# A change to a kernel

A Trainium2 kernel in raw Bass. Each change is traced through the code before it is run; then its result is given, and at the end why.

## The inputs

From the reference program:

~~~python
kernel_name = 'mk_adj_resnorm_d2_adj_r2_8bfd2a'
~~~

The reference program's inputs, by name, type and shape:

~~~text
x: float32 [2048, 128]
adj: float32 [2048, 2048]
L0_gnn_gat_W: float32 [3, 128, 128]
L0_gnn_gat_a: float32 [3, 256, 1]
L0_gnn_edge_Wih: float32 [384, 128]
L0_gnn_edge_Whh: float32 [384, 128]
L0_gnn_edge_bih: float32 [384]
L0_gnn_edge_bhh: float32 [384]
L0_gnn_node_Wih: float32 [384, 128]
L0_gnn_node_Whh: float32 [384, 128]
L0_gnn_node_bih: float32 [384]
L0_gnn_node_bhh: float32 [384]
L1_gnn_W: float32 [128, 128]
L1_gnn_b: float32 [128]
~~~

## The kernel

This version passes the check below. Parts that the changes do not touch are left out, as marked.

~~~python
from contextlib import ExitStack
import concourse.bass as bass
import numpy as np
from concourse import mybir
P = 128
N = 2048
HEADS = 3
NB = N // P
RING = 4
SLOTS = 2 * RING
BANK = 512
NC = N // BANK
TPC = BANK // P
BPG = N // BANK
STEPS = HEADS * TPC
ASLOT = 2
# ... lines 17 to 21 left out
ESLOT = 4
STRIP = 32
BIG = 1e30
ALPHA = 0.2
EPS = 1e-5
LEVELS = 10
STEP = 128.0
# ... lines 29 to 47 left out
def use(c, name):
    return c * len(ORDER) + ORDER.index(name)
# ... lines 50 to 53 left out
EDGE_CHUNKS = [1, 2, 3, 0]
EDGE_BANKS = {"R": 3, "H": 4, "I": 5, "Z": 6}
EDGE_OPS = 5
COLUMN_BANK = 5
EXTREME_BANK = 6
LEVEL_BANK = 7
# ... lines 60 to 87 stand in the diff
    return CELL_USES.index((c, name))
# ... lines 89 to 106 left out
def build(nc, t):
    with ExitStack() as ctx:
        def sb(name, shape, dt=F32):
            return ctx.enter_context(nc.sbuf_tensor(name, shape, dt))
        def sem(name):
            return ctx.enter_context(nc.semaphore(name))
        ring = sb("ring", [P, SLOTS, N])
        x_nat = sb("x_nat", [P, NB, P])
        xT = sb("xT", [P, N])
# ... lines 116 to 120 left out
        ident = sb("ident", [P, P])
# ... lines 122 to 126 left out
        bih = sb("bih", [P, 2, 3])
# ... lines 128 to 134 stand in the diff
        levels = sb("levels", [P, LEVELS])
        level_sel = sb("level_sel", [P, HEADS, P], BF16)
        den_sel = sb("den_sel", [P, STRIP])
# ... lines 138 to 161 left out
        total = sb("total", [P, BANK])
        x1s = sb("x1s", [P, TPC, P])
        x1T = sb("x1T", [P, BANK])
# ... lines 165 to 167 left out
        powers = sb("powers", [P, 2 * TPC])
        zero_sum = sb("zero_sum", [P, TPC])
        minus_half = sb("minus_half", [P, 2 * TPC])
        r_chunk = sb("r_chunk", [P, TPC])
        r_all = sb("r_all", [P, NB])
        def at(first, words):
            return arena[:, first:first + words]
# ... lines 175 to 191 left out
        unsat = at(12480, BANK // 2).bitcast(BF16)
# ... lines 193 to 198 stand in the diff
        x2 = at(2048, N).rearrange("p (b f) -> p b f", b=NB)
        x2n = at(4096, N).rearrange("p (b f) -> p b f", b=NB)
        shift = at(6144, NB)
        stats2 = at(6272, 6 * NB).rearrange("p (b c) -> p b c", b=NB)
        mean2, spread2, var2, rstd2 = (at(6400 + NB * k, NB) for k in range(4))
# ... lines 204 to 213 left out
        x1 = nsT[:, :].rearrange("p (b f) -> p b f", b=NB)
        gmat = supT[:, :].rearrange("p (b f) -> p b f", b=NB)
        ps = ctx.enter_context(nc.psum_tensor("ps", [P, SLOTS, BANK], F32))
        s_ps = ps[:, 6, :]
        cell = ps[:, 7, :]
        names = """x_in offdiag_in prep_in consts_in edge_in late_in load0 load1 load2 load3 load4 load5 load6 load7
# ... lines 220 to 226 stand in the diff
            minus_block minus_weight weighted block_done
# ... lines 228 to 234 stand in the diff
        block = ctx.enter_context(nc.Block())
# ... lines 236 to 248 stand in the diff
            return eng.value_load(neg_flag[0:1, 0:1], min_val=0, max_val=N * N + HEADS)
# ... lines 250 to 252 left out
        def _(sp):
# ... lines 254 to 274 left out
            for k in range(RING):
                sp.wait_ge(S["mask_mm_done"], NB - RING + k + 1)
# ... lines 277 to 287 stand in the diff
                    load(i % RING, t["adj"][i * P:(i + 1) * P, :])
# ... lines 289 to 296 left out
                def conv_block(jb):
# ... lines 298 to 302 left out
                        sp.wait_ge(S["block_done"], NB * (NC - 1) + BPG * (jb - 3 * RING + 1))
# ... lines 304 to 309 stand in the diff
                                 den_inv[STRIP * c:STRIP * c + HEADS, :]).then_inc(S["rden_stored"], 16)
                sp.wait_ge(S["rden_stored"], 16 * NC)
# ... lines 312 to 329 left out
                for jb in range(3 * RING, NB):
# ... lines 331 to 338 stand in the diff
                def load_tile(i):
                    load(i % ASLOT, t["adj"][i * P:(i + 1) * P, :])
# ... lines 341 to 399 left out
                with sp.Fori(1, NB // RING) as it:
                    for k in range(RING):
# ... lines 402 to 413 stand in the diff
# ... lines 414 to 426 left out
# ... lines 427 to 437 stand in the diff
                    pool.wait_ge(loads[RING + c], 16 * (c + 1))
# ... lines 439 to 445 stand in the diff
# ... lines 446 to 460 left out
                def keep(c):
                    pool.wait_ge(S["x1_done"], TPC * c + TPC)
                    nc.gpsimd.tensor_copy(x1[:, TPC * c:TPC * (c + 1), :], x1s[:, :, :]).then_inc(S["x1_kept"], 1)
# ... lines 464 to 477 left out
                for k in range(TPC):
                    diagonals(0, nmin_set, S["nmin_ready"], k + 1, 0, slice(k, k + 1))
                for c in range(NC):
# ... lines 481 to 487 stand in the diff
                fast()
        @block.scalar
        def _(act):
# ... lines 491 to 528 left out
# ... lines 529 to 544 stand in the diff
# ... lines 545 to 568 left out
                def cell_read(c, name):
# ... lines 570 to 575 left out
                    elif name[0] == "L":
                        h = int(name[1])
# ... lines 578 to 591 stand in the diff
# ... lines 592 to 605 left out
                for b in range(NB * NC):
# ... lines 607 to 611 left out
# ... lines 612 to 628 stand in the diff
                        act.wait_ge(S["minus_mm"], c + 1)
                        nc.scalar.activation(minus_rows[:, c * BANK:(c + 1) * BANK], ps[0:HEADS, MINUS_BANKS[c], :],
                                             ACT.Copy).then_inc(S["minus_out"], 1)
                def scale_scores(h):
                    for c in range(NC):
                        act.wait_ge(S["spread_mm"], NC * h + c + 1)
                        nc.scalar.activation(nscore[:, h, c * BANK:(c + 1) * BANK], ps[:, SPREAD_BANKS[h][c], :], ACT.Copy,
                                             scale=ALPHA).then_inc(S["scaled"], 1)
                def gate_out(c, name):
# ... lines 638 to 650 stand in the diff
                                                    ACT.Copy, scale=r_chunk[:, b:b + 1])
                    last.then_inc(S["bank_read"], 1)
# ... lines 653 to 749 left out
                for name in ORDER:
# ... lines 751 to 757 stand in the diff
                fast()
        @block.vector
        def _(dve):
            V = nc.vector
            def split(values, parts, done, count):
                for k in range(SPLIT):
                    part = parts[:, :, 1 + 6 * k:7 + 6 * k]
                    dve.wait_ge(S["u_split"], count)
                    V.tensor_copy(part, values).then_inc(S["upos_ready"], 1)
                    if k < SPLIT - 1:
                        dve.wait_ge(S["upos_ready"], done + k + 1)
                        V.tensor_tensor(values, values, part, ALU.subtract).then_inc(S["u_split"], 1)
                        count += 1
# ... lines 771 to 855 left out
            def edge_mixed(i):
# ... lines 857 to 860 left out
                dve.wait_ge(S["edge_vec"], base + 3)
                V.scalar_tensor_tensor(out=g_i[:, k, :], in0=g_z[:, k, :], scalar=1.0, in1=g_i[:, k, :], op0=ALU.add,
                                       op1=ALU.mult).then_inc(S["edge_vec"], 1)
# ... lines 864 to 878 stand in the diff
                dve.wait_ge(S["cell_vec"], base + 3)
                V.scalar_tensor_tensor(out=g_i[:, k, :], in0=g_z[:, k, :], scalar=1.0, in1=g_i[:, k, :], op0=ALU.add,
                                       op1=ALU.mult).then_inc(S["cell_vec"], 1)
                V.tensor_tensor(total[:, :], nsT[:, cols], g_h[:, k, :], ALU.add).then_inc(S["cell_vec"], 1)
                dve.wait_ge(S["cell_vec"], base + 5)
                V.scalar_tensor_tensor(out=total[:, :], in0=g_i[:, k, :], scalar=0.5, in1=total[:, :], op0=ALU.mult,
                                       op1=ALU.add).then_inc(S["cell_vec"], 1)
# ... lines 886 to 912 left out
            def variance(mean_, spread_, var_, m2a, m2b, moment, base, step, at, done):
                V.tensor_scalar(mean_, mean_, 0.5, None, ALU.mult).then_inc(S[moment], 1)
                V.scalar_tensor_tensor(out=spread_, in0=spread_, scalar=0.25, in1=spread_, op0=ALU.mult,
                                       op1=ALU.mult).then_inc(S[step], 1)
                V.tensor_tensor(var_, m2a, m2b, ALU.add).then_inc(S[step], 1)
                dve.wait_ge(S[step], at + 2)
                V.scalar_tensor_tensor(out=var_, in0=var_, scalar=1.0 / P, in1=spread_, op0=ALU.mult,
                                       op1=ALU.add).then_inc(S[step], 1)
# ... lines 921 to 966 stand in the diff
                    if b == 0:
                        dve.wait_ge(S["row_level"], HEADS)
# ... lines 969 to 987 left out
                def divide(c):
                    dve.wait_ge(S["rden_in"], 16 * (c + 1))
                    for h in range(HEADS):
# ... lines 991 to 994 left out
                        V.tensor_tensor(rden_row[:, h, :], ps[:, acc_bank(c, h), :], rden_row[:, h, :],
                                        ALU.mult).then_inc(S["acc_read"], 1)
                def invert():
                    dve.wait_ge(S["den_mm"], 1)
# ... lines 999 to 1004 stand in the diff
                V.tensor_scalar(unsat, ps[:, LEVEL_BANK, :], LIMIT, None, ALU.is_lt).then_inc(S["unsat_ready"], 1)
                dve.wait_ge(S["unsat_ready"], 1)
                V.tensor_tensor(dens, ps[:, LEVEL_BANK, :], unsat, ALU.mult).then_inc(S["dens_ready"], 1)
# ... lines 1008 to 1017 left out
                for b in range(NB * NC):
# ... lines 1019 to 1050 stand in the diff
                    dve.wait_ge(loads[rs], 16 * tile_loads(a, tile))
                    d = ring[:, rs, bass.ds(i * P, P)]
                    V.tensor_tensor(d, d, offdiag[:, :], ALU.mult).then_inc(S["prep"], 1)
# ... lines 1054 to 1157 left out
                def divide(c):
                    dve.wait_ge(S["bcast_out"], 2 * HEADS * c + 2 * HEADS)
                    for h in range(HEADS):
# ... lines 1161 to 1164 left out
                        V.tensor_tensor(g_rden_row[:, h, :], ps[:, h, :], g_rden_row[:, h, :],
# ... lines 1166 to 1181 stand in the diff
                    depths(c, 0)
# ... lines 1183 to 1213 left out
                divide(NC - 1)
# ... lines 1215 to 1221 stand in the diff
                fast()
        @block.tensor
        def _(pe):
# ... lines 1225 to 1295 left out
            pe.wait_ge(S["edge_in"], 16 * len(edge_loads))
# ... lines 1297 to 1315 stand in the diff
                    pe.wait_ge(S["terms_ready"], SPLIT)
# ... lines 1317 to 1348 left out
                def cell_use(c, name):
# ... lines 1350 to 1358 left out
                    elif name == "s":
                        for h in range(HEADS):
                            pe.wait_ge(S["acc_read"], HEADS * c + h + 1)
                            last = mm(cell, gatW[:, h, :], rden_row[:, h, :], start=h == 0, stop=h == HEADS - 1,
                                      skip_group_check=True)
# ... lines 1364 to 1380 stand in the diff
                    if jb < TAIL_CONV:
# ... lines 1382 to 1389 stand in the diff
                        last.then_inc(S["conv_done"], 1)
# ... lines 1391 to 1411 left out
                for n in range(EARLY_CONV * NC, TAIL_CONV * NC):
                    for k, name, at in TAIL_AT:
# ... lines 1414 to 1428 stand in the diff
                        if h == 2:
# ... lines 1430 to 1461 left out
                def cell_use(c, name):
                    need(pe, S["bank_read"], use(c, name))
                    if name[0] != "T":
# ... lines 1465 to 1469 left out
                        if g != "H":
                            last = mm(cell, wih[:, 1, gate], supT[:, cols], start=True, stop=g == "I")
# ... lines 1472 to 1478 stand in the diff
                        pe.wait_ge(S["x1_done"], TPC * c + TPC)
# ... lines 1480 to 1486 stand in the diff
                        product(c, j, first)
                        if j == 0 and not first:
# ... lines 1489 to 1541 left out
                for c in range(NC + 1):
                    if c < NC:
                        for jb in range(NB - LAST, NB):
                            last = mm(ps[:, c, :], gmat[:, jb, :], ring[:, jb % RING, c * BANK:(c + 1) * BANK],
# ... lines 1546 to 1552 stand in the diff
                fast()
def kernel(x, adj, L0_gnn_gat_W, L0_gnn_gat_a, L0_gnn_edge_Wih, L0_gnn_edge_Whh, L0_gnn_edge_bih, L0_gnn_edge_bhh,
# ... lines 1555 to 1557 left out
    C = np.ascontiguousarray
    adj = np.asarray(adj)
    x = np.asarray(x)
    eye = np.eye(P, dtype=np.float32)
# ... lines 1562 to 1568 left out
    den_sel = np.zeros((P, STRIP), np.float32)
    for c in range(NC):
        for h in range(HEADS):
            first = STRIP * c + LEVELS * h
            level_sel[first + 1:first + LEVELS, h, :] = -STEP
            den_sel[first:first + LEVELS, h] = 1.0
# ... lines 1575 to 1580 stand in the diff
        "node_WihT": C(np.asarray(L0_gnn_node_Wih).T), "node_WhhT": C(np.asarray(L0_gnn_node_Whh).T),
        "edge_bih": C(np.asarray(L0_gnn_edge_bih).reshape(3, P).T),
# ... lines 1583 to 1599 left out
~~~

## The check

Each version is built for the chip and then run in the instruction-level simulator with its race detector on. The run must end, and the outputs must be finite and agree with the reference within bounds. A version can fail by a data race, a semaphore race, a deadlock, NaN or inf, wrong values, a read of memory that it has not written, or a refusal by the build. The simulator fills memory that was never written with NaN and refuses most reads of bytes that still belong to an earlier tile.

## Change 1, to the kernel above

~~~diff
--- before.py
+++ after.py
@@ -60,28 +60,28 @@
 LOOKAHEAD = 2
 CELL_LAG = 2
 def cell_schedule():
-    uses = [(1, "L0", 8), (1, "L1", 9), (1, "L2", 10)]
+    uses = [(0, "W", 4), (1, "L0", 8), (1, "L1", 9), (1, "L2", 10)]
     for c in range(NC - 1):
         first = NB * (c + 1)
         if c:
-            uses.append((c - 1, "Tx1", first))
+            uses.append((c - 1, "Tproj", first))
         uses.append((c, "nH", first + 1))
-        if c:
-            uses.append((c - 1, "Tproj", first + 2))
         uses += [(c, "s", first + 3), (c, "nR", first + 5), (c, "nI", first + 6), (c, "nZ", first + 7)]
         if c + 2 < NC:
             uses += [(c + 2, f"L{h}", first + 8 + h) for h in range(HEADS)]
         uses.append((c, "Ttotal", first + 12))
     return uses
 CELL_AT = cell_schedule()
-TAIL_AT = [(3, "nH", 0), (2, "Tx1", 1), (2, "Tproj", 4), (3, "s", 5), (3, "nR", 8), (3, "nI", 9), (3, "nZ", 11),
-           (3, "Ttotal", 17), (3, "Tx1", 25), (3, "Tproj", 29)]
+TAIL_AT = [(3, "nH", 0), (2, "Tproj", 1), (3, "s", 5), (3, "nR", 8), (3, "nI", 9), (3, "nZ", 11), (3, "Ttotal", 17),
+           (3, "Tproj", 22)]
 CELL_USES = [(c, name) for c, name, at in CELL_AT + TAIL_AT]
-NODE_OPS = 6
+NODE_OPS = 8
+GENERAL_OPS = 6
 CONV_BANKS = [0, 1, 2, 6]
 OUT_BANKS = [3, 4, 5, 7]
 EARLY_CONV = 4
 TAIL_CONV = 12
+PIECES = [(0, 4), (4, 8), (8, 12), (12, 14), (14, 16)]
 def acc_bank(c, h):
     return HEADS * (c % 2) + h
 def cell_index(c, name):
@@ -128,7 +128,10 @@
         bhh = sb("bhh", [P, 2, 3])
         gate_b = sb("gate_b", [P, 2, 2])
         l1WT = sb("l1WT", [P, P])
-        l1b = sb("l1b", [1, P])
+        l1b = sb("l1b", [P, P])
+        center = sb("center", [P, P])
+        l1c = sb("l1c", [P, P])
+        scale_chunk = sb("scale_chunk", [P, TPC])
         ones_row = sb("ones_row", [1, P])
         wa = sb("wa", [P, 2, HEADS])
         sum_sel = sb("sum_sel", [ROWS, 2 * HEADS])
@@ -193,6 +196,7 @@
         dens = at(12736, BANK)
         max_row = at(6144, 2 * per_block).rearrange("p (s h c) -> p s h c", s=2, h=HEADS)
         rden_row = at(9216, per_block).rearrange("p (h c) -> p h c", h=HEADS)
+        diag_row = at(13312, N)
         den_inv = at(16384, BANK)
         sup = at(16896, BANK)
         outT = at(0, N)
@@ -220,7 +224,7 @@
             wa_mm wa_ready u_mm u_split upos_ready diag_zeroed sign_ready neg_ready mask_mm_done ns_early rows_out
             column_mm column_scaled column_ready extreme extreme_mm bound term_step term_exp terms_ready flag_step flagged
             sel_ready diag_ready ns_mm edge_mm edge_read edge_vec edge_cand
-            level_mm level_split unsat_ready dens_ready row_level den_mm den_step rden_stored rden_in
+            level_mm level_split unsat_ready dens_ready row_level den_mm den_step rden_stored rden_in diag_row_in
             spread_mm nscore_ready scaled minus_mm minus_out minus_stored minus_in0 minus_in1
             prep mask_ready rowsum_done paused plus_scored minus_step scored exp_done rden_ready nmin_ready
             group_ready diag_built bcast_mm bcast_out depth other_depth minus_depth exp_block
@@ -228,7 +232,7 @@
             acc_done acc_read s_mm s_evac gate_sum gate_ready const_ready
             cell_mm bank_read cell_vec cand_ready x1_pre x1_stat x1_moment x1_var powers_ready pow_done r_step
             x1_done x1_kept conv_done conv_out outT_done out_tr fin_sum x2_pre fin_stat fin_moment fin_step fin_var
-            pow2_done fin_shift x2_done stored""".split()
+            pow2_done fin_shift x2_done x2_last base_ready bias_ready kept_ready stored""".split()
         S = {n: sem(n) for n in names}
         loads = [S[f"load{k}"] for k in range(SLOTS)]
         minus_in = [S["minus_in0"], S["minus_in1"]]
@@ -236,13 +240,13 @@
         prep_loads = [(gatWT, t["gat_WT"].rearrange("h k f -> k h f")), (gata, t["gat_aT"]), (xT[:, :], t["xT"])]
         const_loads = [(sum_sel[:, :], t["sum_sel"]), (spread_sel, t["spread_sel"]), (ident[:, :], t["ident"]),
                        (ones[:, :], t["ones"]), (levels[:, :], t["levels"]), (level_sel_in, t["level_sel"]),
-                       (den_sel[:, :], t["den_sel"])]
+                       (den_sel[:, :], t["den_sel"]), (center[:, :], t["center"])]
         edge_loads = [(wih[:, 0, :], t["edge_WihT"]), (whh[:, 0, :], t["edge_WhhT"]),
                       (bih[:, 0, :], t["edge_bih"]), (bih[:, 1, :], t["node_bih"]),
                       (bhh[:, 0, :], t["edge_bhh"]), (bhh[:, 1, :], t["node_bhh"])]
         late_loads = [(gatW[:, :, :], t["gat_W"].rearrange("h k f -> k h f")),
                       (wih[:, 1, :], t["node_WihT"]), (whh[:, 1, :], t["node_WhhT"]),
-                      (l1WT[:, :], t["l1WT"]), (l1b[:, :], t["l1b"]), (ones_row[:, :], t["ones_row"]),
+                      (l1WT[:, :], t["l1WT"]), (l1b[:, :], t["l1b"].broadcast_to([P, P])), (ones_row[:, :], t["ones_row"]),
                       (diag[:, :], t["adj_diag"])]
         def flagged(eng):
             eng.wait_ge(S["flagged"], 1)
@@ -277,11 +281,9 @@
                 load(k, t["adj"][k * P:(k + 1) * P, :])
             for dst, src in late_loads:
                 sp.dma_start(dst, src).then_inc(S["late_in"], 16)
-            def store(c):
-                out = t["out"].rearrange("(b p) f -> p b f", p=P)
-                sp.wait_ge(S["x2_done"], TPC * (c + 1))
-                sp.dma_start(out[:, TPC * c:TPC * (c + 1), :],
-                             x2n[:, TPC * c:TPC * (c + 1), :]).then_inc(S["stored"], 16)
+            out = t["out"].rearrange("(b p) f -> p b f", p=P)
+            def store(first, last):
+                sp.dma_start(out[:, first:last, :], x2n[:, first:last, :]).then_inc(S["stored"], 16)
             def fast():
                 def sums_tile(i):
                     sp.wait_ge(S["rowsum_done"], i - RING + 1)
@@ -304,6 +306,7 @@
                     load(jb % RING if jb < 3 * RING else jb - 2 * RING, t["adjT"][jb * P:(jb + 1) * P, :])
                 for i in range(RING, 10):
                     sums_tile(i)
+                sp.dma_start(diag_row, t["diag_row"].broadcast_to([P, N])).then_inc(S["diag_row_in"], 16)
                 sp.wait_ge(S["den_step"], 2)
                 for c in range(NC):
                     sp.dma_start(t["rden_rows"][c * HEADS:(c + 1) * HEADS, :],
@@ -331,8 +334,13 @@
                     conv_block(jb)
                 for jb in range(2 * RING, 3 * RING):
                     conv_block(jb)
-                for c in range(NC):
-                    store(c)
+                for n, (first, last) in enumerate(PIECES):
+                    if n < len(PIECES) - 1:
+                        sp.wait_ge(S["x2_done"], last)
+                    else:
+                        sp.wait_ge(S["x2_last"], last - first)
+                    store(first, last)
+                sp.wait_ge(S["stored"], 16 * len(PIECES))
             def general():
                 sp.wait_ge(S["minus_out"], NC)
                 sp.dma_start(t["minus_rows"], minus_rows).then_inc(S["minus_stored"], 16)
@@ -402,12 +410,13 @@
                         sp.wait_ge(S["conv_done"], RING * it - RING + k + 1)
                         load(k, t["adjT"][bass.ds(it * (RING * P) + k * P, P), :])
                 for c in range(NC):
-                    store(c)
+                    sp.wait_ge(S["x2_done"], TPC * (c + 1))
+                    store(TPC * c, TPC * (c + 1))
+                sp.wait_ge(S["stored"], 16 * NC)
             with sp.If(flagged(sp) > 0):
                 general()
             with sp.Else():
                 fast()
-            sp.wait_ge(S["stored"], 16 * NC)
         @block.gpsimd
         def _(pool):
             nc.gpsimd.memset(minus_half[:, :], -0.5).then_inc(S["const_ready"], 1)
@@ -427,11 +436,10 @@
             def power(c):
                 pool.wait_ge(S["powers_ready"], c + 1)
                 nc.gpsimd.tensor_tensor(powers[:, :], powers[:, :], minus_half[:, :], ALU.pow).then_inc(S["pow_done"], 1)
-            def final_powers(var, out):
-                for c in range(NC):
-                    cols = slice(TPC * c, TPC * (c + 1))
-                    pool.wait_ge(S["fin_var"], c + 1)
-                    nc.gpsimd.tensor_tensor(out[:, cols], var[:, cols], minus_half[:, 0:TPC],
+            def final_powers(pieces):
+                for n, (first, last) in enumerate(pieces):
+                    pool.wait_ge(S["fin_var"], n + 1)
+                    nc.gpsimd.tensor_tensor(rstd2[:, first:last], var2[:, first:last], minus_half[:, 0:last - first],
                                             ALU.pow).then_inc(S["pow2_done"], 1)
             def fast():
                 for c in range(1, NC):
@@ -439,7 +447,7 @@
                     square_diagonal(RING + c, c).then_inc(S["diag_ready"], 1)
                     power(c - 1)
                 power(NC - 1)
-                final_powers(var2, rstd2)
+                final_powers(PIECES)
             def general():
                 def diagonals(c, values, sem_ready, count, spread, tiles=slice(0, TPC)):
                     n = tiles.stop - tiles.start
@@ -481,7 +489,7 @@
                     body(c)
                 power(NC - 1)
                 keep(NC - 1)
-                final_powers(var2, rstd2)
+                final_powers([(TPC * c, TPC * (c + 1)) for c in range(NC)])
             with pool.If(flagged(pool) > 0):
                 general()
             with pool.Else():
@@ -529,16 +537,9 @@
             def column_sums(i, slot):
                 need(act, S["rowsum_done"], i)
                 return nc.scalar.activation(scratch, ring[:, slot, :], ACT.Copy, accum_out=rowsum[:, bass.ds(i, 1)])
-            def finish(banks):
-                for c in range(NC):
-                    act.wait_ge(S["conv_out"], c + 1)
-                    nc.scalar.activation(outT[:, c * BANK:(c + 1) * BANK], ps[:, banks[c], :],
-                                         ACT.Copy).then_inc(S["outT_done"], 1)
-                for c in range(NC):
-                    act.wait_ge(S["fin_shift"], c + 1)
-                    for i in range(TPC * c, TPC * (c + 1)):
-                        nc.scalar.activation(x2n[:, i, :], x2[:, i, :], ACT.Identity, bias=shift[:, i:i + 1],
-                                             scale=rstd2[:, i:i + 1]).then_inc(S["x2_done"], 1)
+            def shifted(i):
+                nc.scalar.activation(x2n[:, i, :], x2[:, i, :], ACT.Identity, bias=shift[:, i:i + 1],
+                                     scale=rstd2[:, i:i + 1]).then_inc(S["x2_done"], 1)
             def fast():
                 def sums_tile(i):
                     act.wait_ge(loads[i % RING], 16 * (NB // RING + 1 + i // RING))
@@ -578,14 +579,17 @@
                         if c > 1:
                             act.wait_ge(S["depth"], NB * (c - 1))
                         last = nc.scalar.activation(max_row[:, c % 2, h, :], cell, ACT.Copy)
-                    elif name == "Tx1":
-                        last = nc.scalar.activation(x1T[:, :], cell, ACT.Copy)
                     else:
-                        act.wait_ge(S["r_step"], 3 * c + 3)
-                        for b in range(TPC):
-                            last = nc.scalar.activation(gmat[:, TPC * c + b, :], cell[:, b * P:(b + 1) * P],
-                                                        ACT.Copy, scale=r_chunk[:, b:b + 1])
+                        last = nc.scalar.activation(l1c[:, :], cell[:, 0:P], ACT.Copy)
                     last.then_inc(S["bank_read"], 1)
+                def scaled_bias(c):
+                    act.wait_ge(S["late_in"], 16 * len(late_loads))
+                    act.wait_ge(S["r_step"], 4 * c + 2)
+                    if c:
+                        act.wait_ge(S["bank_read"], cell_index(c - 1, "Tproj") + 1)
+                    for b in range(TPC):
+                        nc.scalar.activation(x1s[:, b, :], l1b[:, :], ACT.Copy,
+                                             scale=r_chunk[:, b:b + 1]).then_inc(S["bias_ready"], 1)
                 edge_candidate(0)
                 for i in range(RING):
                     sums_tile(i)
@@ -612,17 +616,31 @@
                     if b + LOOKAHEAD < NB * NC:
                         other_depths(b + LOOKAHEAD)
                     for k, name, at in CELL_AT:
-                        if at + CELL_LAG == b and name != "Ttotal":
+                        if at + CELL_LAG == b and name[0] != "T":
                             cell_read(k, name)
+                    if c > 1 and j == 1:
+                        scaled_bias(c - 2)
                     if c and j == 10:
                         candidate(c - 1)
                 for k, name, at in TAIL_AT:
-                    if name == "Ttotal":
+                    if name == "Tproj" and k == NC - 2:
+                        scaled_bias(k)
+                    if name[0] == "T":
                         continue
                     cell_read(k, name)
-                    if (k, name) == (3, "nI"):
+                    if name == "nI":
                         candidate(NC - 1)
-                finish(CONV_BANKS)
+                scaled_bias(NC - 1)
+                for n, (first, last) in enumerate(PIECES):
+                    act.wait_ge(S["conv_out"], n + 1)
+                    c = first // TPC
+                    nc.scalar.activation(outT[:, first * P:last * P],
+                                         ps[:, CONV_BANKS[c], first * P - c * BANK:last * P - c * BANK],
+                                         ACT.Copy).then_inc(S["outT_done"], 1)
+                for n, (first, last) in enumerate(PIECES[:-1]):
+                    act.wait_ge(S["fin_shift"], n + 1)
+                    for i in range(first, last):
+                        shifted(i)
             def general():
                 def minus_rows_out():
                     for c in range(NC):
@@ -638,13 +656,13 @@
                     act.wait_ge(S["cell_mm"], use(c, name) + 1)
                     gate(1, 1, name[1], cell).then_inc(S["bank_read"], 1)
                 def candidate(c):
-                    act.wait_ge(S["cell_vec"], NODE_OPS * c + 2)
+                    act.wait_ge(S["cell_vec"], GENERAL_OPS * c + 2)
                     nc.scalar.activation(g_h[:, 1, :], g_r[:, 1, :], ACT.Tanh).then_inc(S["cand_ready"], 1)
                 def x1T_out(c):
                     act.wait_ge(S["cell_mm"], use(c, "Tx1") + 1)
                     nc.scalar.activation(x1T[:, :], cell, ACT.Copy).then_inc(S["bank_read"], 1)
                 def proj_out(c):
-                    act.wait_ge(S["r_step"], 3 * c + 3)
+                    act.wait_ge(S["r_step"], 4 * c + 4)
                     act.wait_ge(S["cell_mm"], use(c, "Tproj") + 1)
                     for b in range(TPC):
                         last = nc.scalar.activation(row(gmat[:, bass.ds(TPC * c + b, 1), :]), cell[:, b * P:(b + 1) * P],
@@ -751,7 +769,14 @@
                     cell_out(NC - 1, name)
                     if name == "nI":
                         candidate(NC - 1)
-                finish(list(range(NC)))
+                for c in range(NC):
+                    act.wait_ge(S["conv_out"], c + 1)
+                    nc.scalar.activation(outT[:, c * BANK:(c + 1) * BANK], ps[:, c, :],
+                                         ACT.Copy).then_inc(S["outT_done"], 1)
+                for c in range(NC):
+                    act.wait_ge(S["fin_shift"], c + 1)
+                    for i in range(TPC * c, TPC * (c + 1)):
+                        shifted(i)
             with act.If(flagged(act) > 0):
                 general()
             with act.Else():
@@ -864,15 +889,15 @@
                 dve.wait_ge(S["edge_vec"], base + 4)
                 V.scalar_tensor_tensor(out=nsT[:, cols], in0=g_i[:, k, :], scalar=0.5, in1=g_h[:, k, :],
                                        op0=ALU.mult, op1=ALU.add).then_inc(S["edge_vec"], 1)
-            def gated(c, k, last_read):
+            def gated(c, k, last_read, ops):
                 dve.wait_ge(S["bank_read"], last_read + 1)
                 V.scalar_tensor_tensor(out=g_r[:, k, :], in0=g_r[:, k, :], scalar=1.0, in1=g_h[:, k, :], op0=ALU.add,
                                        op1=ALU.mult).then_inc(S["cell_vec"], 1)
-                dve.wait_ge(S["cell_vec"], NODE_OPS * c + 1)
+                dve.wait_ge(S["cell_vec"], ops * c + 1)
                 V.scalar_tensor_tensor(out=g_r[:, k, :], in0=g_r[:, k, :], scalar=0.5, in1=g_i[:, k, :], op0=ALU.mult,
                                        op1=ALU.add).then_inc(S["cell_vec"], 1)
-            def mixed(c, k, last_read):
-                base, cols = NODE_OPS * c, bass.ds(c * BANK, BANK)
+            def mixed(c, k, last_read, ops):
+                base, cols = ops * c, bass.ds(c * BANK, BANK)
                 dve.wait_ge(S["cand_ready"], c + 1)
                 V.tensor_tensor(g_i[:, k, :], xT[:, cols], g_h[:, k, :], ALU.subtract).then_inc(S["cell_vec"], 1)
                 dve.wait_ge(S["bank_read"], last_read + 1)
@@ -921,46 +946,36 @@
                 dve.wait_ge(S[step], at + 3)
                 dve.wait_ge(S[moment], base + 2 if moment == "x1_moment" else base + 1)
                 V.tensor_scalar(var_, var_, EPS, None, ALU.add).then_inc(S[done], 1)
-            def normalise(c, rows):
+            def norm_factors(c, rows_scale):
+                V.tensor_scalar(zero_sum[:, :], zero_sum[:, :], -1.0, 1.0, ALU.mult, ALU.add).then_inc(S["r_step"], 1)
                 dve.wait_ge(S["pow_done"], c + 1)
+                dve.wait_ge(S["r_step"], 4 * c + 1)
+                V.tensor_tensor(r_chunk[:, :], powers[:, TPC:2 * TPC], zero_sum[:, :], ALU.mult).then_inc(S["r_step"], 1)
+                dve.wait_ge(S["r_step"], 4 * c + 2)
+                V.tensor_tensor(rows_scale, r_chunk[:, :], powers[:, 0:TPC], ALU.mult).then_inc(S["r_step"], 1)
+                V.tensor_copy(r_all[:, bass.ds(TPC * c, TPC)], r_chunk[:, :]).then_inc(S["r_step"], 1)
+            def normalise(rows):
                 for b in range(TPC):
                     V.tensor_scalar(rows[:, b, :], rows[:, b, :], mean[:, b:b + 1], powers[:, b:b + 1], ALU.subtract,
                                     ALU.mult).then_inc(S["x1_done"], 1)
-                V.tensor_scalar(zero_sum[:, :], zero_sum[:, :], -1.0, 1.0, ALU.mult, ALU.add).then_inc(S["r_step"], 1)
-                dve.wait_ge(S["r_step"], 3 * c + 1)
-                V.tensor_tensor(r_chunk[:, :], powers[:, TPC:2 * TPC], zero_sum[:, :], ALU.mult).then_inc(S["r_step"], 1)
-                dve.wait_ge(S["r_step"], 3 * c + 2)
-                V.tensor_copy(r_all[:, bass.ds(TPC * c, TPC)], r_chunk[:, :]).then_inc(S["r_step"], 1)
-            def shift_chunk(c):
-                tiles = slice(TPC * c, TPC * (c + 1))
-                dve.wait_ge(S["pow2_done"], c + 1)
+            def shift_piece(n, first, last):
+                tiles = slice(first, last)
+                dve.wait_ge(S["pow2_done"], n + 1)
                 V.scalar_tensor_tensor(out=shift[:, tiles], in0=mean2[:, tiles], scalar=-1.0, in1=rstd2[:, tiles],
                                        op0=ALU.mult, op1=ALU.mult).then_inc(S["fin_shift"], 1)
-            def finish(banks):
-                for c in range(NC):
-                    tiles = slice(TPC * c, TPC * (c + 1))
-                    xc = x2[:, tiles, :].rearrange("p b f -> p (b f)")
-                    dve.wait_ge(S["out_tr"], c + 1)
-                    V.tensor_tensor(xc, ps[:, banks[c], :], gmat[:, tiles, :].rearrange("p b f -> p (b f)"),
-                                    ALU.add).then_inc(S["fin_sum"], 1)
-                    dve.wait_ge(S["fin_sum"], c + 1)
-                    for i in range(TPC * c, TPC * (c + 1)):
-                        V.scalar_tensor_tensor(out=x2[:, i, :], in0=x2[:, i, :], scalar=r_all[:, i:i + 1], in1=x1[:, i, :],
-                                               op0=ALU.mult, op1=ALU.add).then_inc(S["x2_pre"], 1)
-                    for i in range(TPC * c, TPC * (c + 1)):
-                        dve.wait_ge(S["x2_pre"], i + 1)
-                        V.bn_stats(stats2[:, i, :], x2[:, i, :]).then_inc(S["fin_stat"], 1)
-                    dve.wait_ge(S["fin_stat"], TPC * (c + 1))
-                    V.tensor_tensor(mean2[:, tiles], stats2[:, tiles, 1], stats2[:, tiles, 4],
-                                    ALU.add).then_inc(S["fin_moment"], 1)
-                    V.tensor_tensor(spread2[:, tiles], stats2[:, tiles, 1], stats2[:, tiles, 4],
-                                    ALU.subtract).then_inc(S["fin_moment"], 1)
-                    dve.wait_ge(S["fin_moment"], 3 * c + 2)
-                    variance(mean2[:, tiles], spread2[:, tiles], var2[:, tiles], stats2[:, tiles, 2], stats2[:, tiles, 5],
-                             "fin_moment", 3 * c + 2, "fin_step", 3 * c, "fin_var")
-                    if c:
-                        shift_chunk(c - 1)
-                shift_chunk(NC - 1)
+            def final_moments(n, first, last):
+                tiles = slice(first, last)
+                for i in range(first, last):
+                    dve.wait_ge(S["x2_pre"], i + 1)
+                    V.bn_stats(stats2[:, i, :], x2[:, i, :]).then_inc(S["fin_stat"], 1)
+                dve.wait_ge(S["fin_stat"], last)
+                V.tensor_tensor(mean2[:, tiles], stats2[:, tiles, 1], stats2[:, tiles, 4],
+                                ALU.add).then_inc(S["fin_moment"], 1)
+                V.tensor_tensor(spread2[:, tiles], stats2[:, tiles, 1], stats2[:, tiles, 4],
+                                ALU.subtract).then_inc(S["fin_moment"], 1)
+                dve.wait_ge(S["fin_moment"], 3 * n + 2)
+                variance(mean2[:, tiles], spread2[:, tiles], var2[:, tiles], stats2[:, tiles, 2], stats2[:, tiles, 5],
+                         "fin_moment", 3 * n + 2, "fin_step", 3 * n, "fin_var")
             def fast():
                 def depths(b):
                     c, j = block_of(b)
@@ -999,6 +1014,31 @@
                     V.tensor_scalar(den_inv, ps[:, LEVEL_BANK, :], TINY, None, ALU.max).then_inc(S["den_step"], 1)
                     dve.wait_ge(S["den_step"], 1)
                     V.reciprocal(den_inv, den_inv).then_inc(S["den_step"], 1)
+                def turned_rows(c):
+                    cols = slice(c * BANK, (c + 1) * BANK)
+                    dve.wait_ge(S["diag_row_in"], 16)
+                    dve.wait_ge(S["cell_vec"], NODE_OPS * c + 6)
+                    V.tensor_tensor(x1T[:, :], total[:, :], diag_row[:, cols], ALU.mult).then_inc(S["cell_vec"], 1)
+                    dve.wait_ge(S["cell_vec"], NODE_OPS * c + 7)
+                    V.tensor_tensor(x1T[:, :], x1T[:, :], xT[:, cols], ALU.add).then_inc(S["cell_vec"], 1)
+                def projected(c):
+                    dve.wait_ge(S["bias_ready"], TPC * c + TPC)
+                    dve.wait_ge(S["r_step"], 4 * c + 4)
+                    dve.wait_ge(S["cell_mm"], cell_index(c, "Tproj") + 1)
+                    for b in range(TPC):
+                        V.scalar_tensor_tensor(out=gmat[:, TPC * c + b, :], in0=cell[:, b * P:(b + 1) * P],
+                                               scalar=scale_chunk[:, b:b + 1], in1=x1s[:, b, :], op0=ALU.mult,
+                                               op1=ALU.add).then_inc(S["bank_read" if b == TPC - 1 else "base_ready"], 1)
+                def keep(c, rows):
+                    normalise(rows)
+                    dve.wait_ge(S["bank_read"], cell_index(c, "Tproj") + 1)
+                    dve.wait_ge(S["base_ready"], 3 * c + 3)
+                    dve.wait_ge(S["x1_done"], TPC * (c + 1))
+                    for b in range(TPC):
+                        V.scalar_tensor_tensor(out=rows[:, b, :], in0=gmat[:, TPC * c + b, :], scalar=r_chunk[:, b:b + 1],
+                                               in1=rows[:, b, :], op0=ALU.mult, op1=ALU.add).then_inc(S["kept_ready"], 1)
+                def rows_of(c):
+                    return x1[:, TPC * c:TPC * (c + 1), :]
                 edge_gated(0)
                 edge_mixed(0)
                 dve.wait_ge(S["level_split"], 1)
@@ -1019,32 +1059,55 @@
                     c, j = block_of(b)
                     if b:
                         weigh(b)
-                    if c and j == 0 and c > 1:
-                        normalise(c - 2, x1[:, TPC * (c - 2):TPC * (c - 1), :])
+                    if j == 0 and c > 1:
+                        norm_factors(c - 2, scale_chunk[:, :])
                     if b + LOOKAHEAD < NB * NC:
                         depths(b + LOOKAHEAD)
                     if not c:
                         continue
-                    rows = x1[:, TPC * (c - 1):TPC * c, :]
                     if j == 2:
                         divide(c - 1)
+                        if c > 1:
+                            projected(c - 2)
+                    if j == 5 and c > 1:
+                        keep(c - 2, rows_of(c - 2))
                     if j == 9:
-                        gated(c - 1, 0, cell_index(c - 1, "nI"))
+                        gated(c - 1, 0, cell_index(c - 1, "nI"), NODE_OPS)
                     if j == 11:
-                        mixed(c - 1, 0, cell_index(c - 1, "nZ"))
+                        mixed(c - 1, 0, cell_index(c - 1, "nZ"), NODE_OPS)
+                        turned_rows(c - 1)
                     if j == 14:
                         dve.wait_ge(S["cell_mm"], cell_index(c - 1, "Ttotal") + 1)
-                        residual(c - 1, rows, cell_index(c - 1, "Ttotal"), False)
-                normalise(NC - 2, x1[:, TPC * (NC - 2):TPC * (NC - 1), :])
+                        residual(c - 1, rows_of(c - 1), cell_index(c - 1, "Ttotal"), False)
+                norm_factors(NC - 2, scale_chunk[:, :])
                 c = NC - 1
-                rows = x1[:, TPC * c:TPC * NC, :]
                 divide(c)
-                gated(c, 0, cell_index(c, "nI"))
-                mixed(c, 0, cell_index(c, "nZ"))
+                projected(c - 1)
+                keep(c - 1, rows_of(c - 1))
+                gated(c, 0, cell_index(c, "nI"), NODE_OPS)
+                mixed(c, 0, cell_index(c, "nZ"), NODE_OPS)
+                turned_rows(c)
                 dve.wait_ge(S["cell_mm"], cell_index(c, "Ttotal") + 1)
-                residual(c, rows, cell_index(c, "Ttotal"), False)
-                normalise(c, rows)
-                finish(OUT_BANKS)
+                residual(c, rows_of(c), cell_index(c, "Ttotal"), False)
+                norm_factors(c, scale_chunk[:, :])
+                projected(c)
+                keep(c, rows_of(c))
+                dve.wait_ge(S["kept_ready"], NB)
+                for n, (first, last) in enumerate(PIECES):
+                    c = first // TPC
+                    dve.wait_ge(S["out_tr"], n + 1)
+                    for i in range(first, last):
+                        V.scalar_tensor_tensor(out=x2[:, i, :], in0=ps[:, OUT_BANKS[c], i * P - c * BANK:(i + 1) * P - c * BANK],
+                                               scalar=r_all[:, i:i + 1], in1=x1[:, i, :], op0=ALU.mult,
+                                               op1=ALU.add).then_inc(S["x2_pre"], 1)
+                    final_moments(n, first, last)
+                    if n:
+                        shift_piece(n - 1, *PIECES[n - 1])
+                first, last = PIECES[-1]
+                dve.wait_ge(S["pow2_done"], len(PIECES))
+                for i in range(first, last):
+                    V.tensor_scalar(x2n[:, i, :], x2[:, i, :], mean2[:, i:i + 1], rstd2[:, i:i + 1], ALU.subtract,
+                                    ALU.mult).then_inc(S["x2_last"], 1)
             def general():
                 def prepare(a, tile):
                     i, rs = TPC * a + tile, tile_slot(a, tile)
@@ -1166,16 +1229,17 @@
                                         ALU.mult).then_inc(S["acc_read"], 1)
                 def node_cell(c, step):
                     if step == 0:
-                        gated(c, 1, use(c, "nI"))
+                        gated(c, 1, use(c, "nI"), GENERAL_OPS)
                     elif step == 1:
-                        mixed(c, 1, use(c, "nZ"))
+                        mixed(c, 1, use(c, "nZ"), GENERAL_OPS)
                     elif step == 2:
                         if isinstance(c, int):
                             dve.wait_ge(S["x1_kept"], c)
                         dve.wait_ge(S["cell_mm"], use(c, "Ttotal") + 1)
                         residual(c, x1s, use(c, "Ttotal"), True)
                     else:
-                        normalise(c, x1s)
+                        norm_factors(c, scale_chunk[:, :])
+                        normalise(x1s)
                 def body(c, first, last_chunk):
                     if first:
                         dve.wait_ge(S["minus_stored"], 16)
@@ -1215,7 +1279,20 @@
                 for step in range(4):
                     node_cell(NC - 1, step)
                 dve.wait_ge(S["x1_kept"], NC)
-                finish([4 + c for c in range(NC)])
+                for c in range(NC):
+                    tiles = slice(TPC * c, TPC * (c + 1))
+                    xc = x2[:, tiles, :].rearrange("p b f -> p (b f)")
+                    dve.wait_ge(S["out_tr"], c + 1)
+                    V.tensor_tensor(xc, ps[:, 4 + c, :], gmat[:, tiles, :].rearrange("p b f -> p (b f)"),
+                                    ALU.add).then_inc(S["fin_sum"], 1)
+                    dve.wait_ge(S["fin_sum"], c + 1)
+                    for i in range(TPC * c, TPC * (c + 1)):
+                        V.scalar_tensor_tensor(out=x2[:, i, :], in0=x2[:, i, :], scalar=r_all[:, i:i + 1], in1=x1[:, i, :],
+                                               op0=ALU.mult, op1=ALU.add).then_inc(S["x2_pre"], 1)
+                    final_moments(c, TPC * c, TPC * (c + 1))
+                    if c:
+                        shift_piece(c - 1, TPC * (c - 1), TPC * c)
+                shift_piece(NC - 1, TPC * (NC - 1), NB)
             with dve.If(flagged(dve) > 0):
                 general()
             with dve.Else():
@@ -1297,19 +1374,12 @@
             pe.wait_ge(S["column_ready"], 1)
             pe.wait_ge(S["bound"], 1)
             edge_gates(0)
-            def out_transposes(c, bank):
-                pe.wait_ge(S["outT_done"], c + 1)
-                for b in range(TPC):
-                    last = nc.tensor.transpose(ps[:, bank, b * P:(b + 1) * P],
-                                               outT[:, c * BANK + b * P:c * BANK + (b + 1) * P], ident[:, :])
+            def out_transposes(n, first, end, bank):
+                pe.wait_ge(S["outT_done"], n + 1)
+                for i in range(first, end):
+                    last = nc.tensor.transpose(ps[:, bank, i % TPC * P:(i % TPC + 1) * P], outT[:, i * P:(i + 1) * P],
+                                               ident[:, :])
                 last.then_inc(S["out_tr"], 1)
-            def project_rows():
-                for b in range(TPC):
-                    mm(cell[:, b * P:(b + 1) * P], x1T[:, b * P:(b + 1) * P], l1WT[:, :], start=True, stop=False,
-                       skip_group_check=True)
-                    last = mm(cell[:, b * P:(b + 1) * P], ones_row[:, :], l1b[:, :], start=False, stop=True,
-                              skip_group_check=True)
-                return last
             def fast():
                 def level_denominators():
                     pe.wait_ge(S["const_ready"], 3)
@@ -1364,17 +1434,17 @@
                     elif name[0] == "L":
                         last = row_levels(c, int(name[1]), cell)
                     elif name == "Ttotal":
+                        pe.wait_ge(S["cell_vec"], NODE_OPS * c + 6)
+                        for b in range(TPC):
+                            last = nc.tensor.transpose(cell[:, b * P:(b + 1) * P], total[:, b * P:(b + 1) * P], ident[:, :])
+                    elif name == "W":
+                        last = mm(cell[:, 0:P], center[:, :], l1WT[:, :], start=True, stop=True)
+                    else:
                         pe.wait_ge(S["cell_vec"], NODE_OPS * (c + 1))
                         for b in range(TPC):
-                            last = nc.tensor.transpose(cell[:, b * P:(b + 1) * P], total[:, b * P:(b + 1) * P], ident[:, :])
-                    elif name == "Tx1":
-                        pe.wait_ge(S["x1_done"], TPC * c + TPC)
-                        for b in range(TPC):
-                            last = nc.tensor.transpose(cell[:, b * P:(b + 1) * P], x1[:, TPC * c + b, :], ident[:, :])
-                    else:
-                        last = project_rows()
+                            last = mm(cell[:, b * P:(b + 1) * P], x1T[:, b * P:(b + 1) * P], l1c[:, :], start=True, stop=True)
                     last.then_inc(S["cell_mm"], 1)
-                def conv(jb, c, stop=False):
+                def conv(jb, c, stop=False, cols=slice(0, BANK)):
                     if c == 0 and jb % TPC == 0:
                         pe.wait_ge(S["bank_read"], cell_index(jb // TPC, "Tproj") + 1)
                     slot = jb % RING if jb < TAIL_CONV else jb - 2 * RING
@@ -1382,8 +1452,8 @@
                         pe.wait_ge(loads[slot], 16 * (NB // RING + NB // RING + jb // RING + 1))
                     else:
                         pe.wait_ge(loads[slot], 16 * (NC + 1))
-                    return mm(ps[:, CONV_BANKS[c], :], gmat[:, jb, :], ring[:, slot, c * BANK:(c + 1) * BANK],
-                              start=jb == 0, stop=stop, skip_group_check=True)
+                    return mm(ps[:, CONV_BANKS[c], cols], gmat[:, jb, :],
+                              ring[:, slot, c * BANK + cols.start:c * BANK + cols.stop], start=jb == 0, stop=stop, skip_group_check=True)
                 def conv_step(n):
                     last = conv(n // NC, n % NC)
                     if n % NC == NC - 1:
@@ -1414,15 +1484,17 @@
                         if at == n - EARLY_CONV * NC:
                             cell_use(k, name)
                     conv_step(n)
-                for c in range(NC):
-                    if c == 0:
-                        pe.wait_ge(S["bank_read"], cell_index(NC - 1, "Tproj") + 1)
+                pe.wait_ge(S["bank_read"], cell_index(NC - 1, "Tproj") + 1)
+                pe.wait_ge(S["acc_read"], HEADS * NC)
+                for n, (first, end) in enumerate(PIECES):
+                    c = first // TPC
+                    cols = slice(first * P - c * BANK, end * P - c * BANK)
                     for jb in range(TAIL_CONV, NB):
-                        last = conv(jb, c, jb == NB - 1)
+                        last = conv(jb, c, jb == NB - 1, cols)
                     last.then_inc(S["conv_out"], 1)
-                    if c:
-                        out_transposes(c - 1, OUT_BANKS[c - 1])
-                out_transposes(NC - 1, OUT_BANKS[NC - 1])
+                    if n:
+                        out_transposes(n - 1, *PIECES[n - 1], OUT_BANKS[PIECES[n - 1][0] // TPC])
+                out_transposes(len(PIECES) - 1, *PIECES[-1], OUT_BANKS[NC - 1])
             def general():
                 def spread_scores(h):
                     for c in range(NC):
@@ -1472,7 +1544,7 @@
                         if g != "I":
                             last = mm(cell, whh[:, 1, gate], xT[:, cols], start=g == "H", stop=True)
                     elif name == "Ttotal":
-                        pe.wait_ge(S["cell_vec"], NODE_OPS * (c + 1))
+                        pe.wait_ge(S["cell_vec"], GENERAL_OPS * (c + 1))
                         for b in range(TPC):
                             last = nc.tensor.transpose(cell[:, b * P:(b + 1) * P], total[:, b * P:(b + 1) * P], ident[:, :])
                     elif name == "Tx1":
@@ -1480,7 +1552,11 @@
                         for b in range(TPC):
                             last = nc.tensor.transpose(cell[:, b * P:(b + 1) * P], x1s[:, b, :], ident[:, :])
                     else:
-                        last = project_rows()
+                        for b in range(TPC):
+                            mm(cell[:, b * P:(b + 1) * P], x1T[:, b * P:(b + 1) * P], l1WT[:, :], start=True, stop=False,
+                               skip_group_check=True)
+                            last = mm(cell[:, b * P:(b + 1) * P], ones_row[:, :], l1b[0:1, :], start=False, stop=True,
+                                      skip_group_check=True)
                     last.then_inc(S["cell_mm"], 1)
                 def body(c, first, last_chunk):
                     for j in range(NB):
@@ -1546,7 +1622,7 @@
                                       start=False, stop=jb == NB - 1, skip_group_check=True)
                         last.then_inc(S["conv_out"], 1)
                     if c:
-                        out_transposes(c - 1, 3 + c)
+                        out_transposes(c - 1, TPC * (c - 1), TPC * c, 3 + c)
             with pe.If(flagged(pe) > 0):
                 general()
             with pe.Else():
@@ -1575,6 +1651,8 @@
     arrays = {
         "x": C(x), "xT": C(x.T), "adj": C(adj), "adjT": C(adj.T),
         "adj_diag": C(adj.diagonal().reshape(NB, P).T),
+        "diag_row": C(adj.diagonal().reshape(1, N)),
+        "center": eye - np.float32(1.0 / P),
         "gat_W": C(L0_gnn_gat_W), "gat_WT": C(np.asarray(L0_gnn_gat_W).transpose(0, 2, 1)),
         "gat_aT": C(np.asarray(L0_gnn_gat_a).reshape(HEADS, 2, P).transpose(2, 0, 1)),
         "edge_WihT": C(np.asarray(L0_gnn_edge_Wih).T), "edge_WhhT": C(np.asarray(L0_gnn_edge_Whh).T),
~~~

### Trace

1. Inventory, in diff order.
- Schedule: use `(0,"W",4)` is added, `Tx1` dropped, `Tproj` moved. NODE_OPS is 8, GENERAL_OPS 6, PIECES has five entries.
- Buffers: l1b [P,P], center, l1c, scale_chunk, and diag_row at arena words 13312..15359.
- Semaphores: diag_row_in, x2_last, base_ready, bias_ready, kept_ready.
- SP: stores per piece, a diag_row load, and the final waits moved into the branches.
- Pool: final powers per piece.
- ACT: l1c read-out, `scaled_bias`, and outT evacuated per piece from CONV_BANKS 0,1,2,6.
- DVE: norm_factors, turned_rows, projected, keep, per-piece finish reading OUT_BANKS 3,4,5,7.
- PE: W product, Tproj from x1T and l1c, conv with column slices, transposes per piece.
- Host: diag_row and center arrays.

2. Algebra. W gives `center.T @ l1WT`, so raw x1T times l1c is the centred projection. `projected` multiplies it by r*rstd and adds r*b. `keep` forms gmat*r + x1, and the finish forms conv*r plus that. This equals the former (conv+gmat)*r + x1, so the values hold. Dropping `Tx1` loses nothing.

3. cell_vec. For c=0, gated gives 1 and 2, mixed gives 3 to 6, and turned_rows waits 6, makes 7, waits 7, makes 8. Ttotal waits 6 and Tproj waits 8. For c=3 the base is 24 and Tproj waits 32. The general path passes 6 throughout. The counts agree.

4. r_step. Each chunk makes 4: zero_sum, r_chunk, rows_scale, r_all. ACT waits `4 * c + 2`, which covers r_chunk. Could norm_factors(c+1) overwrite r_chunk under ACT? `projected(c)` waits `bias_ready` TPC*c+TPC before DVE reaches it, so no. x1s is rewritten only after `bank_read` for Tproj(c-1).

5. mean and powers. In chunk c, keep(c-2) reads them at j=5 and residual(c-1) rewrites them at j=14. In the tail keep(2) precedes residual(3). zero_sum is now transformed first, and its earlier write stands in omitted residual lines, so nothing is concluded from it.

6. x1T reuse. turned_rows(1) runs at DVE b=43. projected(0) at b=34 already waited for Tproj(0) in cell_mm. In the tail projected(2) precedes turned_rows(3). No old read remains.

7. Can the moved Tproj deadlock? PE issues Tproj(0) at 32, after residual(0) at DVE b=30 has read Ttotal. nH(1) at PE 33 needs DVE b=34. There divide(1) needs accumulation ending at block 31, and projected(0) needs scaled_bias(0) at ACT b=33, which needs norm_factors(0) at DVE b=32. ACT formerly read Tx1 at the same b=34, after its own lookahead. The printed waits form no cycle. In the tail nH(3), Tproj(2), s(3) are met by ACT, DVE, then divide(3), which already ran.

8. W. ACT reads it at b=6 in the final else and increments bank_read. center rides in const_loads. l1WT rides in late_loads, and the PE wait on late_in is not printed, nor is the guard between DVE's LEVEL_BANK read and the first cell use. Both remain undecided.

9. projected puts base_ready on three operations and bank_read on the fourth. The Trainium skill's ScalarE/VectorE/GpSimdE queue description in "PSUM — Partial Sum Buffer" is strict FIFO. `keep` additionally waits base_ready 3*c+3, bank_read and x1_done before its reads.

10. Finish counts. fin_moment uses base 3n+2 and variance makes the third, fin_step base is 3n. fin_var and pow2_done go to 5. shift_piece covers pieces 0..3, ACT makes x2_done 14, and SP waits 4, 8, 12, 14, then x2_last 2. stored must reach 80. The last piece waits pow2_done 5. All are reachable.

11. Conv pieces. Pieces 0..2 each own a bank. Piece 3 is tiles 12..13, bank 6 columns 0..255. Piece 4 is tiles 14..15, bank 6 columns 256..511. Accumulation started with a full-width jb=0 matmul, and the tail uses start=False, so splitting does not clear partial sums.

12. Is bank 6 still shared by engines after the split? PE finishes piece 3 with `last.then_inc(S["conv_out"], 1)`, value 4, then calls `out_transposes(2, ...)`, which waits outT_done 3, then runs piece 4 matmuls into `ps[:, 6, 256:512]`. ACT for piece 3 waits only `conv_out` >= 4 and reads `ps[:, 6, 0:256]`. Before piece 4 PE has waited outT_done 3, while ACT's piece 3 read makes 4. Nothing makes PE wait for that read. Both cover all 128 partitions of bank 6.

13. Does the column split make this safe? The bytes are disjoint, but the Trainium skill, "PSUM — Partial Sum Buffer", states that two engines on one bank and quadrant collide even at disjoint columns, and that guarding must go by bank × quadrant. The removed form filled the whole of bank 6 before conv_out 4, and PE touched it no more.

14. Bank 7. out_transposes(3) writes columns 0..255 and gives out_tr 4. DVE then reads them in `scalar_tensor_tensor`. PE's out_transposes(4) waits only outT_done 5 and writes columns 256..511 of bank 7. ACT can reach 5 with no help from DVE, so a second unordered pair exists.

15. Other new accesses. OUT_BANKS 3..5 are guarded by `acc_read` 12. outT slices are disjoint. diag_row clears printed neighbours dens (end 13248) and den_inv (start 16384), though omitted arena views could lie there. New SBUF growth is about 1 KiB and the total cannot be formed. The scalar_tensor_tensor operands have at most one PSUM input each, which is legal.

16. Weighing. Sums, counts and the cell ordering trace clean. The firm finding is the half-bank split: PE write against ACT read in bank 6, then PE write against DVE read in bank 7, with no semaphore between. It comes before any output trouble. A byte-level detector would let it through, which keeps a pass quite possible. The forecast is a PSUM bank conflict.

Verdict before the run: it fails with a data race (chance of passing: 46 in 100).

### Result

The version failed with a data race.

~~~text
PsumBankConflict: PSUM bank conflict (core 0): Activation READ(ps) and the earlier PE WRITE(ps) both use PSUM bank 6, partitions 0-31, and nothing orders them: the earlier instruction is PE instruction #802 and engine Activation is only synchronized with PE instructions through #794.
Prior Instruction I-9605 :  PE Matmult wait:S[load7]>=80 out=[dt.float32@ps_set+3328:[[4096, 128], [1, 256]]] in=[dt.float32@ring_set+16128:[[16384, 128], [1, 256]], dt.float32@supT_set+1920:[[2048, 128], [1, 128]]] start_tensor_calc=False stop_tensor_calc=True tile_size=(128, 128) tile_position=(0, 0)  update:S[conv_out]++1
Current Instruction I-2520 : ACT Activation wait:S[conv_out]>=4 out=[dt.float32@arena_set+1536:[[18944, 128], [1, 256]]] in=[dt.float32@ps_set+3072:[[4096, 128], [1, 256]], 0, 1, 0] func=ActivationFunctionType.Copy  update:S[outT_done]++1
~~~

## Trying a fix

Steps 12 and 13 found it: Activation I-2520, waiting `conv_out` >= 4, reads bank 6 columns 0..255 unordered against PE #802 (I-9605), piece 4's last matmul. Step 14's bank 7 pair is mended too. PE must await `outT_done` 4; the last transposes need their own bank.

~~~diff
--- before.py
+++ after.py
@@ -79,5 +79,5 @@
 GENERAL_OPS = 6
 CONV_BANKS = [0, 1, 2, 6]
-OUT_BANKS = [3, 4, 5, 7]
+OUT_BANKS = [3, 4, 5, 7, 0]
 EARLY_CONV = 4
 TAIL_CONV = 12
@@ -1098,5 +1098,5 @@
                     dve.wait_ge(S["out_tr"], n + 1)
                     for i in range(first, last):
-                        V.scalar_tensor_tensor(out=x2[:, i, :], in0=ps[:, OUT_BANKS[c], i * P - c * BANK:(i + 1) * P - c * BANK],
+                        V.scalar_tensor_tensor(out=x2[:, i, :], in0=ps[:, OUT_BANKS[n], i * P - c * BANK:(i + 1) * P - c * BANK],
                                                scalar=r_all[:, i:i + 1], in1=x1[:, i, :], op0=ALU.mult,
                                                op1=ALU.add).then_inc(S["x2_pre"], 1)
@@ -1490,10 +1490,12 @@
                     c = first // TPC
                     cols = slice(first * P - c * BANK, end * P - c * BANK)
+                    if first % TPC:
+                        pe.wait_ge(S["outT_done"], n)
                     for jb in range(TAIL_CONV, NB):
                         last = conv(jb, c, jb == NB - 1, cols)
                     last.then_inc(S["conv_out"], 1)
                     if n:
-                        out_transposes(n - 1, *PIECES[n - 1], OUT_BANKS[PIECES[n - 1][0] // TPC])
-                out_transposes(len(PIECES) - 1, *PIECES[-1], OUT_BANKS[NC - 1])
+                        out_transposes(n - 1, *PIECES[n - 1], OUT_BANKS[n - 1])
+                out_transposes(len(PIECES) - 1, *PIECES[-1], OUT_BANKS[len(PIECES) - 1])
             def general():
                 def spread_scores(h):
~~~

Piece 4's matmuls now follow ACT's read of piece 3, which needs only `conv_out` 4, so no cycle appears. Piece 4's transposes enter bank 0, read by ACT before `outT_done` 1 and by DVE's divide before `acc_read` 12; PE has waited for both. No count or space changes. The remaining risk is a later fault in the finish or the stores, which the message hid; the printed counts there agree, so a pass is likely. Chance of passing: 85 in 100.

The patched version passed the check.

The pass confirms that the bank 6 and bank 7 accesses no longer conflict in the simulator; the patched version was not run on a chip. The bank 6 wait and the move of the last transposes were not tested apart, so the bank 7 change is not proven by itself. The last transposes did not strictly need a bank of their own: a PE wait for DVE's piece 3 reads, `x2_pre` >= 14, would order that pair in bank 7 as well, but it was not run. It is a cure that keeps all five pieces. It makes piece 4's matmuls wait for ACT's piece 3 read; filling bank 6 before raising `conv_out` to 4 would also order that pair.

## Why change 1 failed

The deciding rule is that PSUM is guarded by bank × quadrant, not by bytes; "PSUM — Partial Sum Buffer" states it. Before the change each finishing bank, bank 7 included, was filled whole before the semaphore that let its reader start.

A chip would be exposed too: the page measures PE writes against ScalarE reads at disjoint columns raising `PSUM_COLLISION`, with wrong data read, when they overlap in time. This kernel on a chip: not run.

The trace in hindsight. The forecast was right. Step 12 decided it and step 13 supplied the rule.

Step 14's second pair, PE's last transposes into bank 7 against DVE's read after `out_tr` 4, is real in the failing code but not reported. The patched version lacks it: those transposes go to bank 0, whose ACT read finished before `outT_done` 5.

Step 16's doubt about a byte-level detector is settled, since the checker goes by bank. Steps 5, 8 and 15 left points open on omitted lines (`zero_sum`, the `late_in` wait, the first cell use, arena views). The patched version leaves the lines printed for those points unchanged, and it passed the check.

To carry over. When a per-bank PSUM stage is split into column pieces, check that the producer's write of the next piece waits for the reader of the previous piece in that bank, that all writes are ordered before the first read, or that the next piece goes to another bank; disjoint columns do not help. The same holds for any two of these engines' accesses to one bank and quadrant, reads and writes alike.
